# Rows sweep rescheduled: a third transpose buffer, first transposes issued one panel early, and row sums interleaved with high parts on the Scalar engine

A Trainium2 kernel in raw Bass, reviewed for correctness before it was run.

## The reference

~~~python
import numpy as np
import jax
import jax.numpy as jnp
def _softmax(x, axis=-1):
    return jax.nn.softmax(x, axis=axis)
def _gelu(x):
    return jax.nn.gelu(x, approximate=True)
def _silu(x):
    return jax.nn.silu(x)
def _sigmoid(x):
    return jax.nn.sigmoid(x)
def _layernorm(x, axis=-1, eps=1e-05):
    m = jnp.mean(x, axis=axis, keepdims=True)
    v = jnp.var(x, axis=axis, keepdims=True)
    return (x - m) / jnp.sqrt(v + eps)
def _scatter_add(tgt, idx, src, axis=0):
    return tgt.at[idx].add(src)
def _segment_sum(src, seg, n):
    return jax.ops.segment_sum(src, seg, n)
kernel_name = 'mk_adj_resnorm_d1_adj_r2_5ab0a3'
def setup_inputs(seed: int=0):
    np.random.seed(seed)
    _w = jnp.asarray
    def _rec_inputs():
        import jax
        import jax.numpy as jnp
        _gk = jax.random.key(seed)
        x = -0.0002928 + 1 * jax.random.normal(jax.random.fold_in(_gk, 1), (8192, 256), jnp.float32)
        _a = jax.random.bernoulli(jax.random.fold_in(_gk, 2), 0.00195312, (8192, 8192))
        _a = jnp.logical_or(_a, jnp.swapaxes(_a, -1, -2))
        _a = jnp.logical_or(_a, jnp.eye(8192, dtype=bool))
        _af = _a.astype(jnp.float32)
        _af = _af * jax.random.uniform(jax.random.fold_in(_gk, 3), (8192, 8192), jnp.float32, 0.05, 1)
        adj = _af
        return (x, adj)
    x, adj = _rec_inputs()
    def _L0_gnn_setup():
        import jax, jax.numpy as jnp
        import numpy as np
        EPS = 1e-08
        key = jax.random.key(seed)
        k1, k2, k3, k4 = jax.random.split(key, 4)
        N, IN, OUT = (4096, 256, 256)
        x = jax.random.normal(k1, (N, IN), dtype=jnp.float32)
        adj = jax.random.uniform(k2, (N, N), dtype=jnp.float32)
        W = jax.random.normal(k3, (OUT, IN), dtype=jnp.float32) * (1.0 / np.sqrt(IN))
        b = jax.random.normal(k4, (OUT,), dtype=jnp.float32) * 0.01
        return {'x': x, 'adj': adj, 'W': W, 'b': b}
    _L0_gnn_all = _L0_gnn_setup()
    _L0_gnn_in = {k: v for k, v in _L0_gnn_all.items() if k in ('W', 'b')}
    del _L0_gnn_all
    return {'x': x, 'adj': adj, 'L0_gnn_W': _L0_gnn_in['W'], 'L0_gnn_b': _L0_gnn_in['b']}
def reference(x, adj, L0_gnn_W, L0_gnn_b):
    import jax
    import jax.numpy as jnp
    def _L0_gnn_ref(x, adj, W, b):
        import jax, jax.numpy as jnp
        import numpy as np
        EPS = 1e-08
        deg = adj.sum(axis=1)
        dis = (deg + EPS) ** (-0.5)
        a_norm = dis[:, None] * adj * dis[None, :]
        h = a_norm @ x
        return h @ W.T + b
    x = _layernorm(x + _L0_gnn_ref(x, adj, L0_gnn_W, L0_gnn_b), axis=-1)
    return x
_drawn_inputs = setup_inputs
def setup_inputs(seed=0):
    import zlib
    import numpy as np
    out = dict(_drawn_inputs(seed))
    spreads = {}
    factors = {'L0_gnn_b': 6.272}
    for name, (base, spread) in spreads.items():
        noise = np.random.default_rng([zlib.crc32(name.encode()), seed]).standard_normal(out[name].shape)
        drawn = base * np.exp(spread * noise) if base else spread * noise
        out[name] = jnp.asarray(drawn.astype(out[name].dtype))
    for name, factor in factors.items():
        out[name] = (out[name] * factor).astype(out[name].dtype)
    return out
~~~

## The kernel before

This version passed the check below.

~~~python
import concourse.bass as bass
from concourse import mybir
from concourse.alu_op_type import AluOpType as ALU
from contextlib import ExitStack
F32 = mybir.dt.float32
F32R = mybir.dt.float32r
ACT = mybir.ActivationFunctionType
AX_X = mybir.AxisListType.X
P = 128
N = 8192
D = 256
Q = 32
PANELS = N // P
TILES = 8
CHUNKS = PANELS // TILES
GROUPS = CHUNKS
CW = TILES * P
QUARTERS = 4
QW = N // QUARTERS
ROWGROUPS = P // Q
RING = 3
DEG_EPS = 1e-8
NORM_EPS = 1e-5
FIRST_CHUNKS = TILES * sum(range(GROUPS))
FIRST_PANELS = PANELS - TILES
TURN = CHUNKS + 1
FOLD_AFTER = 0
SPREAD_AFTER, SAVE_AFTER, DEGREES_AFTER, Y_AFTER = 0, 1, 2, 5
def dve_rows(g, k):
    return {0: (4, 4, 4, 4, 2, 1, 0, 0), 2: (4, 4, 4, 0, 0, 0, 0, 0)}.get(k, (0,) * GROUPS)[g]
def sums_before(g, k, idle):
    return TILES * sum(dve_rows(j, k) != idle for j in range(g))
LATE_CHUNKS = (7, 4, 5, 6)
def place_of(c):
    return (c, 0) if c < QUARTERS else (LATE_CHUNKS.index(c), 1)
def rows_order(g):
    return {5: [0, 1, 2, 4, 3], 6: [0, 1, 4, 2, 3, 5], 7: [0, 1, 4, 2, 5, 3, 6]}.get(g, list(range(g)))
def split_by(g, k):
    return -(-(k + 1) * g // QUARTERS)
def rows_base(g):
    return TILES * sum(range(g))
def cols_base(g):
    return FIRST_CHUNKS + TILES * TURN * g
def ring_slot(t, period):
    return 1 if period > 1 and period % RING == 1 and t == period - 1 else t % RING
def ring_distances():
    periods = [("rows", g, g) for g in range(1, GROUPS)] + [("cols", g, TURN) for g in range(GROUPS // 2)]
    used, n, found = {}, 0, {}
    for sweep, g, period in periods:
        least = [RING] * period
        for _ in range(TILES):
            for t in range(period):
                slot = ring_slot(t, period)
                least[t] = min(least[t], n - used.get(slot, -RING))
                used[slot] = n
                n += 1
        found[sweep, g] = least
    return found
def gnn_kernel(nc, adj_rows, adj_cols, x, x_t, w_t, bias, out, partial):
    x_panels = x.rearrange("(n p) d -> n p d", p=P)
    out_panels = out.rearrange("(n p) d -> n p d", p=P)
    ctx = ExitStack()
    with ctx:
        def sb(name, shape, dt=F32):
            return ctx.enter_context(nc.sbuf_tensor(name, shape, dt))
        def sem(name):
            return ctx.enter_context(nc.semaphore(name))
        raw = sb("raw", [P, QUARTERS, QW])
        tr = sb("tr", [P, 2, CW])
        hi = sb("hi", [P, RING, CW], F32R)
        lo = sb("lo", [P, RING, CW], F32R)
        y = sb("y", [P, PANELS, 2 * D], F32R)
        wt_sb = sb("wt_sb", [P, 2, D])
        xt_sb = sb("xt_sb", [P, 2, P])
        bias_sb = sb("bias_sb", [P, D])
        same_row = sb("same_row", [P, Q])
        minus_half = sb("minus_half", [P, 1])
        ones = sb("ones", [P, 1])
        sums = sb("sums", [P, 2, QUARTERS, ROWGROUPS])
        row_sum = sb("row_sum", [P, ROWGROUPS])
        spread = sb("spread", [P, ROWGROUPS, Q])
        deg_col = sb("deg_col", [P, 1])
        dis = sb("dis", [P, PANELS])
        spill = sb("spill", [P, D])
        raw_more = sb("raw_more", [P, CW])
        res = tr[:, 0, :].rearrange("p (i j d) -> p i j d", i=2, j=2)
        part = tr[:, 1, :].rearrange("p (i j d) -> p i j d", i=2, j=2)
        z = sb("z", [P, 2, D])
        stats = sb("stats", [P, 6])
        mean_var = sb("mean_var", [P, 2])
        var_eps = sb("var_eps", [P, 1])
        rstd = sb("rstd", [P, 1])
        prod = ctx.enter_context(nc.psum_tensor("prod", [P, 2, 2 * D], F32))
        y_ps = ctx.enter_context(nc.psum_tensor("y_ps", [P, 2 * D], F32))
        deg_ps = ctx.enter_context(nc.psum_tensor("deg_ps", [P, 2 * D], F32))
        unused = ctx.enter_context(nc.psum_tensor("unused", [P, ROWGROUPS, QW // ROWGROUPS], F32))
        rows_in = [sem(f"rows_in{k}") for k in range(QUARTERS)]
        cols_in = [sem(f"cols_in{k}") for k in range(TURN)]
        const_in = sem("const_in")
        xt_in = sem("xt_in")
        res_in = sem("res_in")
        consts_made = sem("consts_made")
        act_summed = [sem(f"act_summed{k}") for k in range(QUARTERS)]
        dve_summed = [sem(f"dve_summed{k}") for k in range(QUARTERS)]
        transposed = sem("transposed")
        hi_done = sem("hi_done")
        lo_done = sem("lo_done")
        chunk_used = sem("chunk_used")
        row_sum_done = sem("row_sum_done")
        spread_done = sem("spread_done")
        fold_done = sem("fold_done")
        deg_done = sem("deg_done")
        dis_done = sem("dis_done")
        y_ps_done = sem("y_ps_done")
        y_hi_done = sem("y_hi_done")
        y_done = sem("y_done")
        half_read = sem("half_read")
        prod_read = sem("prod_read")
        spill_out = sem("spill_out")
        res_done = sem("res_done")
        z_done = sem("z_done")
        stats_done = sem("stats_done")
        mean_var_done = sem("mean_var_done")
        var_done = sem("var_done")
        rstd_done = sem("rstd_done")
        out_done = sem("out_done")
        out_stored = [sem(f"out_stored{j}") for j in range(2)]
        block = ctx.enter_context(nc.Block())
        def wait_apart(eng, semaphore, count):
            eng.compute_val(count)
            eng.wait_ge(consts_made, 3 + ROWGROUPS)
            eng.wait_ge(semaphore, count)
        def raw_chunk(slot):
            return raw[:, slot // 2, slot % 2 * CW:(slot % 2 + 1) * CW] if slot < CHUNKS else raw_more[:, :]
        distances = ring_distances()
        def wait_summed(wait, g, q, k):
            if dve_rows(g, k) < ROWGROUPS:
                wait(act_summed[k], sums_before(g, k, ROWGROUPS) + q + 1)
            if dve_rows(g, k) > 0:
                wait(dve_summed[k], sums_before(g, k, 0) + q + 1)
        def turn_chunk(g, t):
            return (0, g + t) if t < CHUNKS - g else (1, t - 1)
        def turn_panels(g, i):
            return g * TILES + i, (GROUPS - 1 - g) * TILES + i
        def res_loads(g, i):
            return (3 * TILES if g > 0 else 0) + max(g - 1, 0) * 4 * TILES + (4 if g > 0 else 3) * (i + 1)
        @block.sync
        def _(sp):
            def load_quarter(p, k):
                sp.dma_start(raw[:, k, :], adj_rows[p, k, :, :]).then_inc(rows_in[k], 16)
            def wait_quarter_used(g, p, q, k):
                wait_summed(lambda semaphore, count: wait_apart(sp, semaphore, count), g, q, k)
                places = [t for t, c in enumerate(rows_order(g)) if place_of(c)[0] == k]
                if places:
                    wait_apart(sp, transposed, rows_base(g) + q * g + places[-1] + 1)
            for k in range(QUARTERS):
                load_quarter(0, k)
            for g in range(GROUPS):
                last = g == GROUPS - 1
                with sp.Fori(0, TILES - 1 if last else TILES) as q:
                    p = g * TILES + q
                    for k in range(QUARTERS):
                        wait_quarter_used(g, p, q, k)
                        load_quarter(p + 1, k)
            def load_chunk(g, i, t):
                j, c = turn_chunk(g, t)
                sp.dma_start(raw_chunk(t), adj_cols[turn_panels(g, i)[j], c, :, :]).then_inc(cols_in[t], 16)
            def load_res(g, i):
                turn = g * TILES + i
                if not isinstance(turn, int) or turn > 0:
                    wait_apart(sp, res_in, 16 * res_loads(g, i - 1))
                if not isinstance(turn, int) or turn > 1:
                    wait_apart(sp, z_done, 2 * turn - 2)
                for j, p in enumerate(turn_panels(g, i)):
                    sp.dma_start(res[:, i % 2, j, :], x_panels[p, :, :]).then_inc(res_in, 16)
                    if g > 0 or j > 0:
                        sp.dma_start(part[:, i % 2, j, :], partial[p, :, :]).then_inc(res_in, 16)
            load_chunk(0, 0, TURN - 1)
            for t in range(CHUNKS):
                if t % 2 == 0:
                    wait_quarter_used(GROUPS - 1, PANELS - 1, TILES - 1, t // 2)
                load_chunk(0, 0, t)
            sp.wait_ge(lo_done, FIRST_CHUNKS)
            sp.wait_ge(spill_out, 16 * FIRST_PANELS)
            load_res(0, 0)
            def load_turn(g, i):
                for t in range(TURN):
                    wait_apart(sp, lo_done, cols_base(g) + (i - 1) * TURN + t + 1)
                    load_chunk(g, i, t)
                    if t == 2:
                        load_res(g, i)
            load_turn(0, 1)
            for g in range(GROUPS // 2):
                with sp.Fori(2 if g == 0 else 0, TILES) as i:
                    load_turn(g, i)
        @block.gpsimd
        def _(pool):
            pool.dma_start(wt_sb[:, :, :], w_t).then_inc(const_in, 16)
            pool.dma_start(bias_sb[:, :], bias).then_inc(const_in, 16)
            pool.dma_start(xt_sb[:, :, :], x_t[0, :, :, :]).then_inc(xt_in, 16)
            pool.memset(minus_half[:, :], -0.5).then_inc(consts_made, 1)
            pool.memset(ones[:, :], 1.0).then_inc(consts_made, 1)
            pool.memset(same_row[:, :], 0.0).then_inc(consts_made, 1)
            for a in range(ROWGROUPS):
                pool.wait_ge(consts_made, 3 + a)
                pool.affine_select(out=same_row[:, :], in_=same_row[:, :], compare_op=ALU.not_equal, fill=1.0,
                                   base=-Q * a, pattern=[[-1, Q]], channel_multiplier=1).then_inc(consts_made, 1)
            def powers(p):
                wait_apart(pool, deg_done, p + 1)
                pool.tensor_tensor(dis[:, bass.ds(p, 1)], deg_col[:, :], minus_half[:, :], ALU.pow)\
                    .then_inc(dis_done, 1)
            def store_partial(p):
                pool.wait_ge(prod_read, p - TILES + 1)
                pool.dma_start(partial[p, :, :], spill[:, :]).then_inc(spill_out, 16)
            def load_xt(p):
                pool.wait_ge(y_ps_done, p)
                pool.dma_start(xt_sb[:, :, :], x_t[p, :, :, :]).then_inc(xt_in, 16)
            with pool.Fori(1, TILES + 1) as p:
                powers(p - 1)
                load_xt(p)
            with pool.Fori(TILES + 1, PANELS) as p:
                powers(p - 1)
                load_xt(p)
                store_partial(p - 1)
            powers(PANELS - 1)
            store_partial(PANELS - 1)
            def add_bias(g, i):
                wait_apart(pool, res_in, 16 * res_loads(g, i))
                for j in range(2):
                    pool.tensor_tensor(res[:, i % 2, j, :], res[:, i % 2, j, :], bias_sb[:, :], ALU.add)\
                        .then_inc(res_done, 1)
            def finish(g, i):
                for j, p in enumerate(turn_panels(g, i)):
                    done = 2 * (g * TILES + i) + j + 1
                    pool.wait_ge(var_done, done)
                    pool.tensor_tensor(rstd[:, :], var_eps[:, :], minus_half[:, :], ALU.pow).then_inc(rstd_done, 1)
                    pool.wait_ge(out_done, done)
                    pool.dma_start(out_panels[p, :, :], z[:, j, :]).then_inc(out_stored[j], 16)
            for g in range(GROUPS // 2):
                with pool.Fori(0, TILES) as i:
                    add_bias(g, i)
                    finish(g, i)
            for j in range(2):
                pool.wait_ge(out_stored[j], 16 * PANELS // 2)
        @block.scalar
        def _(act):
            def sum_quarter(g, q, k):
                p = g * TILES + q
                act.wait_ge(rows_in[k], 16 * (p + 1))
                before = [j for j in range(k) if dve_rows(g, j) < ROWGROUPS]
                if before:
                    act.wait_ge(act_summed[before[-1]], sums_before(g, before[-1], ROWGROUPS) + q + 1)
                elif not isinstance(p, int) or p > 0:
                    act.wait_ge(act_summed[QUARTERS - 1], p)
                for r in range(dve_rows(g, k), ROWGROUPS):
                    ins = act.activation(unused[:, r, :], raw[:, k, r * QW // ROWGROUPS:(r + 1) * QW // ROWGROUPS],
                                         ACT.Copy, accum_out=sums[:, p % 2, k, r:r + 1])
                ins.then_inc(act_summed[k], 1)
            def high_part(src, n, slot, distance):
                used = n - distance + 1
                if not isinstance(used, int) or used > 0:
                    act.wait_ge(chunk_used, used)
                act.activation(hi[:, slot, :], src, ACT.Copy).then_inc(hi_done, 1)
            def y_high(p):
                act.wait_ge(dis_done, p + 1)
                act.wait_ge(y_ps_done, p + 1)
                act.activation(y[:, p, 0:D], y_ps[:, 0:D], ACT.Copy, scale=dis[:, bass.ds(p, 1)])\
                    .then_inc(y_hi_done, 1)
            def rows_panel(g, q):
                p, n0 = g * TILES + q, rows_base(g) + q * g
                if not isinstance(p, int) or p > 1:
                    act.wait_ge(row_sum_done, p - 1)
                for k in range(QUARTERS):
                    if dve_rows(g, k) < ROWGROUPS:
                        sum_quarter(g, q, k)
                    if g >= QUARTERS and k == QUARTERS - 1:
                        y_high(p - 1)
                    for c in range(split_by(g, k - 1), split_by(g, k)):
                        act.wait_ge(transposed, n0 + c + 1)
                        high_part(tr[:, c % 2, :], n0 + c, ring_slot(c, g), distances["rows", g][c])
                    if g < QUARTERS and k == 2 and (not isinstance(p, int) or p > 0):
                        y_high(p - 1)
            for g in range(GROUPS):
                peeled = {0: 2, 1: 1}.get(g, 0)
                for q in range(peeled):
                    rows_panel(g, q)
                with act.Fori(peeled, TILES) as q:
                    rows_panel(g, q)
            def cols_turn(g, i):
                for t in range(TURN):
                    act.wait_ge(cols_in[t], 16 * (g * TILES + i + 1))
                    high_part(raw_chunk(t), cols_base(g) + i * TURN + t, ring_slot(t, TURN),
                              distances["cols", g][t])
                    if (g, t) == (0, 1) and isinstance(i, int):
                        y_high(PANELS - 1)
            cols_turn(0, 0)
            for g in range(GROUPS // 2):
                with act.Fori(1 if g == 0 else 0, TILES) as i:
                    cols_turn(g, i)
        @block.vector
        def _(dve):
            dve.wait_ge(consts_made, 3 + ROWGROUPS)
            def transpose(g, n0, c):
                split = n0 + c - 1 if c >= 2 else n0
                if not isinstance(split, int) or split > 0:
                    dve.wait_ge(lo_done, split)
                k, half = place_of(rows_order(g)[c])
                blocks = raw[:, k, :].rearrange("p (r t c) -> p t r c", r=ROWGROUPS, c=Q)
                blocks = blocks[:, half * TILES:(half + 1) * TILES]
                dve.transpose(tr[:, c % 2, :].rearrange("p (t r c) -> p t r c", t=TILES, c=Q), blocks)\
                    .then_inc(transposed, 1)
            def low_part(src, n, slot):
                dve.wait_ge(hi_done, n + 1)
                dve.tensor_tensor(lo[:, slot, :], src, hi[:, slot, :].bitcast(F32), ALU.subtract)\
                    .then_inc(lo_done, 1)
            def sum_quarter(g, p, k):
                rows = dve_rows(g, k)
                dve.wait_ge(rows_in[k], 16 * (p + 1))
                dve.tensor_reduce(sums[:, p % 2, k, 0:rows],
                                  raw[:, k, :].rearrange("p (r c) -> p r c", r=ROWGROUPS)[:, 0:rows, :],
                                  AX_X, ALU.add).then_inc(dve_summed[k], 1)
            def spread_sums(g, q):
                p = g * TILES + q
                for k in range(QUARTERS):
                    wait_summed(dve.wait_ge, g, q, k)
                dve.tensor_reduce(row_sum[:, :], sums[:, p % 2, :, :].rearrange("p k r -> p r k"), AX_X, ALU.add)\
                    .then_inc(row_sum_done, 1)
                dve.wait_ge(row_sum_done, p + 1)
                if not isinstance(p, int) or p > 0:
                    dve.wait_ge(fold_done, p)
                dve.tensor_tensor(spread[:, :, :], same_row[:, None, :].to_broadcast([P, ROWGROUPS, Q]),
                                  row_sum[:, :, None].to_broadcast([P, ROWGROUPS, Q]), ALU.mult)\
                    .then_inc(spread_done, 1)
            def degrees(p):
                dve.wait_ge(fold_done, p + 1)
                if not isinstance(p, int) or p > 0:
                    dve.wait_ge(dis_done, p)
                dve.tensor_scalar(deg_col[:, :], deg_ps[:, 0:1], DEG_EPS, None, ALU.add).then_inc(deg_done, 1)
            def y_low(p):
                dve.wait_ge(y_hi_done, p + 1)
                dve.scalar_tensor_tensor(out=y[:, p, D:2 * D], in0=y_ps[:, 0:D], scalar=dis[:, bass.ds(p, 1)],
                                         in1=y[:, p, 0:D].bitcast(F32), op0=ALU.mult, op1=ALU.subtract)\
                    .then_inc(y_done, 1)
            def save_partial(p, chunks):
                m = p - TILES
                dve.wait_ge(chunk_used, chunks)
                if not isinstance(m, int) or m > 0:
                    dve.wait_ge(spill_out, 16 * m)
                dve.tensor_copy(spill[:, :], prod[:, p % 2, D:2 * D]).then_inc(half_read, 1)
                dve.wait_ge(half_read, m + 1)
                dve.tensor_tensor(spill[:, :], prod[:, p % 2, 0:D], spill[:, :], ALU.add).then_inc(prod_read, 1)
            def rows_panel(g, q, with_last, with_partial):
                p, n0 = g * TILES + q, rows_base(g) + q * g
                before = (g - 1, TILES - 1) if isinstance(q, int) and q == 0 else (g, q - 1)
                def next_transpose(c):
                    dve.wait_ge(rows_in[place_of(rows_order(g)[c])[0]], 16 * (p + 1))
                    transpose(g, n0, c)
                if g > 0:
                    next_transpose(0)
                for c in range(max(g, 1)):
                    last = c >= g - 1
                    if c + 1 < g:
                        next_transpose(c + 1)
                    if g > 0:
                        low_part(tr[:, c % 2, :], n0 + c, ring_slot(c, g))
                    if with_last and c == SPREAD_AFTER:
                        spread_sums(*before)
                    if c == 0 and dve_rows(g, 0) > 0:
                        sum_quarter(g, p, 0)
                    if with_partial and (c == SAVE_AFTER or last and c < SAVE_AFTER):
                        save_partial(p - 1, n0)
                    if with_last and (c == DEGREES_AFTER or last and c < DEGREES_AFTER):
                        degrees(p - 1)
                    if with_last and (c == Y_AFTER or last and c < Y_AFTER):
                        y_low(p - 1)
                    if last and dve_rows(g, 2) > 0:
                        sum_quarter(g, p, 2)
            for g in range(GROUPS):
                peeled = 2 if g <= 1 else 1
                for q in range(peeled):
                    rows_panel(g, q, with_last=g + q > 0, with_partial=g * TILES + q > TILES)
                with dve.Fori(peeled, TILES) as q:
                    rows_panel(g, q, with_last=True, with_partial=g > 0)
            spread_sums(GROUPS - 1, TILES - 1)
            def add_up(g, i, j):
                p, seq = turn_panels(g, i)[j], 2 * (g * TILES + i) + j
                m = FIRST_PANELS + seq
                chunks = cols_base(g) + i * TURN + (CHUNKS - g if j == 0 else TURN)
                ours = part[:, i % 2, j, :]
                dve.wait_ge(chunk_used, chunks)
                dve.wait_ge(res_done, seq + 1)
                if g > 0 or not isinstance(i, int) or i > 0:
                    dve.wait_ge(out_stored[j], 16 * (g * TILES + i))
                if g > 0 or j > 0:
                    dve.tensor_tensor(ours, prod[:, j, D:2 * D], ours, ALU.add).then_inc(half_read, 1)
                else:
                    dve.tensor_copy(ours, prod[:, j, D:2 * D]).then_inc(half_read, 1)
                dve.wait_ge(half_read, m + 1)
                dve.tensor_tensor(ours, prod[:, j, 0:D], ours, ALU.add).then_inc(prod_read, 1)
                dve.wait_ge(prod_read, m + 1)
                dve.scalar_tensor_tensor(out=z[:, j, :], in0=ours, scalar=dis[:, bass.ds(p, 1)],
                                         in1=res[:, i % 2, j, :], op0=ALU.mult, op1=ALU.add).then_inc(z_done, 1)
                wait_apart(dve, z_done, seq + 1)
                dve.bn_stats(stats[:, :], z[:, j, :]).then_inc(stats_done, 1)
                wait_apart(dve, stats_done, seq + 1)
                dve.bn_aggr(mean_var[:, :], stats[:, :]).then_inc(mean_var_done, 1)
                dve.wait_ge(mean_var_done, seq + 1)
                dve.tensor_scalar(var_eps[:, :], mean_var[:, 1:2], NORM_EPS, None, ALU.add).then_inc(var_done, 1)
            def normalise(g, i, j):
                dve.wait_ge(rstd_done, 2 * (g * TILES + i) + j + 1)
                dve.tensor_scalar(z[:, j, :], z[:, j, :], mean_var[:, 0:1], rstd[:, :], ALU.subtract, ALU.mult)\
                    .then_inc(out_done, 1)
            def finish(g, i, t, before):
                for (of_g, of_i), place in ((before, t + TURN), ((g, i), t)):
                    for j in range(2):
                        end = CHUNKS - of_g if j == 0 else TURN
                        if of_i is not None and place == end + 1 + j:
                            add_up(of_g, of_i, j)
                        if of_i is not None and place == end + 2 + j:
                            normalise(of_g, of_i, j)
            def cols_turn(g, i, before):
                for t in range(TURN):
                    low_part(raw_chunk(t), cols_base(g) + i * TURN + t, ring_slot(t, TURN))
                    finish(g, i, t, before)
                    if before[1] is None:
                        if t == 0:
                            degrees(PANELS - 1)
                        if t == 1:
                            save_partial(PANELS - 1, FIRST_CHUNKS)
                        if t == 3:
                            y_low(PANELS - 1)
            for g in range(GROUPS // 2):
                cols_turn(g, 0, (g - 1, TILES - 1) if g > 0 else (0, None))
                if g == 0:
                    cols_turn(0, 1, (0, 0))
                with dve.Fori(2 if g == 0 else 1, TILES) as i:
                    cols_turn(g, i, (g, i - 1))
            for j, step in ((1, add_up), (1, normalise)):
                step(GROUPS // 2 - 1, TILES - 1, j)
        @block.tensor
        def _(pe):
            def fold_sums(p):
                pe.wait_ge(spread_done, p + 1)
                if not isinstance(p, int) or p > 0:
                    pe.wait_ge(deg_done, p)
                pe.matmul(deg_ps[:, 0:1], spread[:, :, :].rearrange("p r c -> p (r c)"), ones[:, :],
                          start=True, stop=True).then_inc(fold_done, 1)
            def x_w(p):
                pe.wait_ge(xt_in, 16 * (p + 1))
                if not isinstance(p, int) or p > 0:
                    pe.wait_ge(y_done, p)
                for h in range(2):
                    ins = pe.matmul(y_ps[:, 0:D], xt_sb[:, h, :], wt_sb[:, h, :], start=h == 0, stop=h == 1)
                ins.then_inc(y_ps_done, 1)
            def multiply(bank, n, slot, c, first, last):
                pe.wait_ge(lo_done, n + 1)
                for t in range(TILES):
                    tile = c * TILES + t
                    cols = slice(t * P, (t + 1) * P)
                    def by_high(stop):
                        return pe.matmul(prod[:, bank, :], hi[:, slot, cols], y[:, tile, :],
                                         start=first and t == 0, stop=stop)
                    def by_low():
                        return pe.matmul(prod[:, bank, D:2 * D], lo[:, slot, cols], y[:, tile, 0:D],
                                         start=False, stop=False)
                    if t < TILES - 1:
                        by_high(False)
                        by_low()
                    else:
                        by_low()
                        by_high(last).then_inc(chunk_used, 1)
            def rows_panel(g, q, with_last):
                p, n0 = g * TILES + q, rows_base(g) + q * g
                m = p - TILES
                if with_last and g <= 1:
                    fold_sums(p - 1)
                    x_w(p - 1)
                if g > 0 and (not isinstance(m, int) or m > 1):
                    pe.wait_ge(prod_read, m - 1)
                for t, c in enumerate(rows_order(g)):
                    if c == g - 1:
                        pe.wait_ge(y_done, TILES * g)
                    multiply(p % 2, n0 + t, ring_slot(t, g), c, t == 0, t == g - 1)
                    if g > 1 and t == FOLD_AFTER:
                        fold_sums(p - 1)
                        x_w(p - 1)
            pe.wait_ge(const_in, 32)
            for g in range(GROUPS):
                peeled = 2 if g <= 1 else 0
                for q in range(peeled):
                    rows_panel(g, q, with_last=g + q > 0)
                with pe.Fori(peeled, TILES) as q:
                    rows_panel(g, q, with_last=True)
            fold_sums(PANELS - 1)
            x_w(PANELS - 1)
            for g in range(GROUPS // 2):
                with pe.Fori(0, TILES) as i:
                    for t in range(TURN):
                        j, c = turn_chunk(g, t)
                        if t in (0, CHUNKS - g):
                            pe.wait_ge(prod_read, FIRST_PANELS + 2 * (g * TILES + i) + j - 1)
                        if c == CHUNKS - 1:
                            pe.wait_ge(y_done, PANELS)
                        multiply(j, cols_base(g) + i * TURN + t, ring_slot(t, TURN), c,
                                 t in (0, CHUNKS - g), c == CHUNKS - 1)
def kernel(x, adj, L0_gnn_W, L0_gnn_b):
    import numpy as _np
    import concourse.bacc as _bacc
    from concourse import mybir as _mybir
    from concourse.bass_utils import run_bass_kernel_spmd as _run
    x, adj, w, b = (_np.asarray(a) for a in (x, adj, L0_gnn_W, L0_gnn_b))
    arrays = {
        "adj_rows": _np.ascontiguousarray(_np.stack([
            adj.reshape(PANELS, ROWGROUPS, Q, CHUNKS, TILES, ROWGROUPS, Q)[:, :, :, chunks]
            for chunks in (list(range(QUARTERS)), list(LATE_CHUNKS))
        ]).transpose(1, 4, 6, 3, 2, 0, 5, 7)).reshape(PANELS, QUARTERS, P, QW),
        "adj_cols": _np.ascontiguousarray(
            adj.reshape(PANELS, P, CHUNKS, TILES, P).transpose(0, 2, 4, 3, 1)
        ).reshape(PANELS, CHUNKS, P, CW),
        "x": _np.ascontiguousarray(x),
        "x_t": _np.ascontiguousarray(x.reshape(PANELS, P, 2, P).transpose(0, 3, 2, 1)),
        "w_t": _np.ascontiguousarray(w.reshape(D, 2, P).transpose(2, 1, 0)),
        "bias": _np.ascontiguousarray(_np.broadcast_to(b, (P, D))),
    }
    nc = _bacc.Bacc("TRN2", target_bir_lowering=False, num_devices=1)
    f32 = _mybir.dt.float32
    ins = {k: nc.dram_tensor(k, a.shape, f32, kind="ExternalInput").ap() for k, a in arrays.items()}
    out = nc.dram_tensor("out", (N, D), f32, kind="ExternalOutput").ap()
    partial = nc.dram_tensor("partial", (PANELS, P, D), f32).ap()
    gnn_kernel(nc, out=out, partial=partial, **ins)
    r = _run(nc, [arrays], core_ids=[0])
    return r.results[0]["out"]
~~~

## The change

The change keeps the Scalar and Vector engines from waiting on each other during the rows sweep. Transposed chunks now rotate through three buffers (`tr[:, 0]`, `tr[:, 1]` and `raw_more`, idle until the column sweep), and the Vector engine issues each panel's first transpose at the end of the previous panel. The Scalar engine spreads its high parts evenly among the single-row-group sums instead of clustering them by quarter. `y_low` moves to the end of the panel, the first Vector sum moves to the start, and the ninth column chunk is loaded only once `raw_more` is free.

~~~diff
--- before.py
+++ after.py
@@ -24,9 +24,9 @@
 FIRST_CHUNKS = TILES * sum(range(GROUPS))
 FIRST_PANELS = PANELS - TILES
 TURN = CHUNKS + 1
 FOLD_AFTER = 0
-SPREAD_AFTER, SAVE_AFTER, DEGREES_AFTER, Y_AFTER = 0, 1, 2, 5
+SPREAD_AFTER, SAVE_AFTER, DEGREES_AFTER = 0, 1, 2
 def dve_rows(g, k):
     return {0: (4, 4, 4, 4, 2, 1, 0, 0), 2: (4, 4, 4, 0, 0, 0, 0, 0)}.get(k, (0,) * GROUPS)[g]
 def sums_before(g, k, idle):
     return TILES * sum(dve_rows(j, k) != idle for j in range(g))
@@ -34,10 +34,8 @@
 def place_of(c):
     return (c, 0) if c < QUARTERS else (LATE_CHUNKS.index(c), 1)
 def rows_order(g):
     return {5: [0, 1, 2, 4, 3], 6: [0, 1, 4, 2, 3, 5], 7: [0, 1, 4, 2, 5, 3, 6]}.get(g, list(range(g)))
-def split_by(g, k):
-    return -(-(k + 1) * g // QUARTERS)
 def rows_base(g):
     return TILES * sum(range(g))
 def cols_base(g):
     return FIRST_CHUNKS + TILES * TURN * g
@@ -66,8 +64,9 @@
         def sem(name):
             return ctx.enter_context(nc.semaphore(name))
         raw = sb("raw", [P, QUARTERS, QW])
         tr = sb("tr", [P, 2, CW])
+        raw_more = sb("raw_more", [P, CW])
         hi = sb("hi", [P, RING, CW], F32R)
         lo = sb("lo", [P, RING, CW], F32R)
         y = sb("y", [P, PANELS, 2 * D], F32R)
         wt_sb = sb("wt_sb", [P, 2, D])
@@ -81,9 +80,8 @@
         spread = sb("spread", [P, ROWGROUPS, Q])
         deg_col = sb("deg_col", [P, 1])
         dis = sb("dis", [P, PANELS])
         spill = sb("spill", [P, D])
-        raw_more = sb("raw_more", [P, CW])
         res = tr[:, 0, :].rearrange("p (i j d) -> p i j d", i=2, j=2)
         part = tr[:, 1, :].rearrange("p (i j d) -> p i j d", i=2, j=2)
         z = sb("z", [P, 2, D])
         stats = sb("stats", [P, 6])
@@ -131,8 +129,11 @@
             eng.wait_ge(consts_made, 3 + ROWGROUPS)
             eng.wait_ge(semaphore, count)
         def raw_chunk(slot):
             return raw[:, slot // 2, slot % 2 * CW:(slot % 2 + 1) * CW] if slot < CHUNKS else raw_more[:, :]
+        def tr_slot(c, g):
+            slot = ring_slot(c, g)
+            return tr[:, slot, :] if slot < 2 else raw_more[:, :]
         distances = ring_distances()
         def wait_summed(wait, g, q, k):
             if dve_rows(g, k) < ROWGROUPS:
                 wait(act_summed[k], sums_before(g, k, ROWGROUPS) + q + 1)
@@ -174,14 +175,14 @@
                 for j, p in enumerate(turn_panels(g, i)):
                     sp.dma_start(res[:, i % 2, j, :], x_panels[p, :, :]).then_inc(res_in, 16)
                     if g > 0 or j > 0:
                         sp.dma_start(part[:, i % 2, j, :], partial[p, :, :]).then_inc(res_in, 16)
-            load_chunk(0, 0, TURN - 1)
             for t in range(CHUNKS):
                 if t % 2 == 0:
                     wait_quarter_used(GROUPS - 1, PANELS - 1, TILES - 1, t // 2)
                 load_chunk(0, 0, t)
             sp.wait_ge(lo_done, FIRST_CHUNKS)
+            load_chunk(0, 0, TURN - 1)
             sp.wait_ge(spill_out, 16 * FIRST_PANELS)
             load_res(0, 0)
             def load_turn(g, i):
                 for t in range(TURN):
@@ -243,20 +244,21 @@
             for j in range(2):
                 pool.wait_ge(out_stored[j], 16 * PANELS // 2)
         @block.scalar
         def _(act):
-            def sum_quarter(g, q, k):
+            def sum_rows(g, q, k, r):
                 p = g * TILES + q
-                act.wait_ge(rows_in[k], 16 * (p + 1))
-                before = [j for j in range(k) if dve_rows(g, j) < ROWGROUPS]
-                if before:
-                    act.wait_ge(act_summed[before[-1]], sums_before(g, before[-1], ROWGROUPS) + q + 1)
-                elif not isinstance(p, int) or p > 0:
-                    act.wait_ge(act_summed[QUARTERS - 1], p)
-                for r in range(dve_rows(g, k), ROWGROUPS):
-                    ins = act.activation(unused[:, r, :], raw[:, k, r * QW // ROWGROUPS:(r + 1) * QW // ROWGROUPS],
-                                         ACT.Copy, accum_out=sums[:, p % 2, k, r:r + 1])
-                ins.then_inc(act_summed[k], 1)
+                if r == dve_rows(g, k):
+                    act.wait_ge(rows_in[k], 16 * (p + 1))
+                    before = [j for j in range(k) if dve_rows(g, j) < ROWGROUPS]
+                    if before:
+                        act.wait_ge(act_summed[before[-1]], sums_before(g, before[-1], ROWGROUPS) + q + 1)
+                    elif not isinstance(p, int) or p > 0:
+                        act.wait_ge(act_summed[QUARTERS - 1], p)
+                ins = act.activation(unused[:, r, :], raw[:, k, r * QW // ROWGROUPS:(r + 1) * QW // ROWGROUPS],
+                                     ACT.Copy, accum_out=sums[:, p % 2, k, r:r + 1])
+                if r == ROWGROUPS - 1:
+                    ins.then_inc(act_summed[k], 1)
             def high_part(src, n, slot, distance):
                 used = n - distance + 1
                 if not isinstance(used, int) or used > 0:
                     act.wait_ge(chunk_used, used)
@@ -269,18 +271,20 @@
             def rows_panel(g, q):
                 p, n0 = g * TILES + q, rows_base(g) + q * g
                 if not isinstance(p, int) or p > 1:
                     act.wait_ge(row_sum_done, p - 1)
-                for k in range(QUARTERS):
-                    if dve_rows(g, k) < ROWGROUPS:
-                        sum_quarter(g, q, k)
-                    if g >= QUARTERS and k == QUARTERS - 1:
+                ours = [(k, r) for k in range(QUARTERS) for r in range(dve_rows(g, k), ROWGROUPS)]
+                c = 0
+                for at, (k, r) in enumerate(ours):
+                    while c < g and c * len(ours) <= at * g:
+                        if g >= QUARTERS and c == g - 1:
+                            y_high(p - 1)
+                        act.wait_ge(transposed, n0 + c + 1)
+                        high_part(tr_slot(c, g), n0 + c, ring_slot(c, g), distances["rows", g][c])
+                        c += 1
+                    if g < QUARTERS and (k, r) == (QUARTERS - 1, 0) and (not isinstance(p, int) or p > 0):
                         y_high(p - 1)
-                    for c in range(split_by(g, k - 1), split_by(g, k)):
-                        act.wait_ge(transposed, n0 + c + 1)
-                        high_part(tr[:, c % 2, :], n0 + c, ring_slot(c, g), distances["rows", g][c])
-                    if g < QUARTERS and k == 2 and (not isinstance(p, int) or p > 0):
-                        y_high(p - 1)
+                    sum_rows(g, q, k, r)
             for g in range(GROUPS):
                 peeled = {0: 2, 1: 1}.get(g, 0)
                 for q in range(peeled):
                     rows_panel(g, q)
@@ -299,16 +303,17 @@
                     cols_turn(g, i)
         @block.vector
         def _(dve):
             dve.wait_ge(consts_made, 3 + ROWGROUPS)
-            def transpose(g, n0, c):
-                split = n0 + c - 1 if c >= 2 else n0
+            def transpose(g, p, n, c):
+                k, half = place_of(rows_order(g)[c])
+                dve.wait_ge(rows_in[k], 16 * (p + 1))
+                split = n - 1 if g > 1 and not (g == 2 and isinstance(n, int) and n == rows_base(2)) else n
                 if not isinstance(split, int) or split > 0:
                     dve.wait_ge(lo_done, split)
-                k, half = place_of(rows_order(g)[c])
                 blocks = raw[:, k, :].rearrange("p (r t c) -> p t r c", r=ROWGROUPS, c=Q)
                 blocks = blocks[:, half * TILES:(half + 1) * TILES]
-                dve.transpose(tr[:, c % 2, :].rearrange("p (t r c) -> p t r c", t=TILES, c=Q), blocks)\
+                dve.transpose(tr_slot(c, g).rearrange("p (t r c) -> p t r c", t=TILES, c=Q), blocks)\
                     .then_inc(transposed, 1)
             def low_part(src, n, slot):
                 dve.wait_ge(hi_done, n + 1)
                 dve.tensor_tensor(lo[:, slot, :], src, hi[:, slot, :].bitcast(F32), ALU.subtract)\
@@ -348,40 +353,40 @@
                     dve.wait_ge(spill_out, 16 * m)
                 dve.tensor_copy(spill[:, :], prod[:, p % 2, D:2 * D]).then_inc(half_read, 1)
                 dve.wait_ge(half_read, m + 1)
                 dve.tensor_tensor(spill[:, :], prod[:, p % 2, 0:D], spill[:, :], ALU.add).then_inc(prod_read, 1)
-            def rows_panel(g, q, with_last, with_partial):
+            def rows_panel(g, q, with_last, with_partial, next_g):
                 p, n0 = g * TILES + q, rows_base(g) + q * g
                 before = (g - 1, TILES - 1) if isinstance(q, int) and q == 0 else (g, q - 1)
-                def next_transpose(c):
-                    dve.wait_ge(rows_in[place_of(rows_order(g)[c])[0]], 16 * (p + 1))
-                    transpose(g, n0, c)
-                if g > 0:
-                    next_transpose(0)
+                if dve_rows(g, 0) > 0:
+                    sum_quarter(g, p, 0)
                 for c in range(max(g, 1)):
                     last = c >= g - 1
-                    if c + 1 < g:
-                        next_transpose(c + 1)
+                    if not last:
+                        transpose(g, p, n0 + c + 1, c + 1)
+                    elif next_g and g > 1:
+                        transpose(next_g, p + 1, n0 + g, 0)
                     if g > 0:
-                        low_part(tr[:, c % 2, :], n0 + c, ring_slot(c, g))
+                        low_part(tr_slot(c, g), n0 + c, ring_slot(c, g))
+                    if next_g and g <= 1:
+                        transpose(next_g, p + 1, n0 + g, 0)
                     if with_last and c == SPREAD_AFTER:
                         spread_sums(*before)
-                    if c == 0 and dve_rows(g, 0) > 0:
-                        sum_quarter(g, p, 0)
                     if with_partial and (c == SAVE_AFTER or last and c < SAVE_AFTER):
                         save_partial(p - 1, n0)
                     if with_last and (c == DEGREES_AFTER or last and c < DEGREES_AFTER):
                         degrees(p - 1)
-                    if with_last and (c == Y_AFTER or last and c < Y_AFTER):
-                        y_low(p - 1)
-                    if last and dve_rows(g, 2) > 0:
-                        sum_quarter(g, p, 2)
+                if with_last:
+                    y_low(p - 1)
+                if dve_rows(g, 2) > 0:
+                    sum_quarter(g, p, 2)
             for g in range(GROUPS):
                 peeled = 2 if g <= 1 else 1
                 for q in range(peeled):
-                    rows_panel(g, q, with_last=g + q > 0, with_partial=g * TILES + q > TILES)
-                with dve.Fori(peeled, TILES) as q:
-                    rows_panel(g, q, with_last=True, with_partial=g > 0)
+                    rows_panel(g, q, with_last=g + q > 0, with_partial=g * TILES + q > TILES, next_g=g)
+                with dve.Fori(peeled, TILES - 1) as q:
+                    rows_panel(g, q, with_last=True, with_partial=g > 0, next_g=g)
+                rows_panel(g, TILES - 1, with_last=True, with_partial=g > 0, next_g=(g + 1) % GROUPS)
             spread_sums(GROUPS - 1, TILES - 1)
             def add_up(g, i, j):
                 p, seq = turn_panels(g, i)[j], 2 * (g * TILES + i) + j
                 m = FIRST_PANELS + seq
~~~

## The check

The check is the build for the chip, then a run in the instruction-level simulator with its race detector on. The run must end, and the outputs must be finite and agree with the reference within bounds. The ways it can end:

A. it passes
B. a data race: two accesses to the same memory (SBUF, PSUM or DRAM) that nothing orders, a PSUM bank conflict among them
C. a semaphore race: a wait that different increments can meet, or an increment or clear that is not ordered with a wait and can change what the wait sees
D. deadlock or hang: instructions wait on each other for ever, whether the build finds the cycle, the simulator stops, or the run times out
E. NaN or inf turns up in an output or on the way
F. wrong values: finite, but they differ from the reference by more than the check allows
G. a read of memory that was never written or still holds another tile's data, or an access out of bounds
H. the build refuses the kernel: no space, an operand or instruction that the hardware rules do not allow, or a check of the builder such as low-precision accumulation
I. the chip stops the program with an error

## The review, before the run

**Transpose buffers (least trusted).** `tr_slot` follows `ring_slot`. The Vector engine writes a slot; the Scalar `high_part` and Vector `low_part` read it. `low_part` n waits `hi_done` n+1, so `lo_done >= n-1` frees chunks up to n-2. Transpose n may therefore wait for only n-1 if chunk n-1 is in another slot.
- Slots for g=2..7 are 01, 012, 0121, 01201, 012012, 0120121. Neighbours always differ, and no panel ends on slot 0, so the next panel's first chunk is safe.
- g=1 always uses slot 0 and takes `split = n`.
- The 1→2 step is n = 0+7+1 = 8 = `rows_base(2)`. It is an int because the last panel is peeled, so it also takes `split = n`. For g<=1 the transpose follows `low_part`, so it does not wait on itself.

**Counts.** Panel (0,7) issues chunk 0. Each later panel issues its chunks 1..g-1, then n0+g for the next panel. At q=7, n0+g = `rows_base(g+1)`. `(g + 1) % GROUPS` is 0 after g=7, so nothing is issued for panel 64. The total is 224, in order of n, matching `transposed >= n0 + c + 1` on Scalar and the SP's place counts.

**Raw quarters.** The early transpose waits `rows_in[0] >= 16*(p+2)`. SP reloads that quarter only after the sums and `transposed` for its panel, so one load per semaphore is in flight.

**Deadlock from the early wait.** Loading (p+1, 0) needs panel p-1 entirely used and quarter 0 of panel p used.
- For g<=3 Vector sums all of quarter 0, and `sum_quarter(g, p, 0)` now runs first in the panel.
- For g=4..7 Scalar finishes quarter 0 by `at` = 1, 2, 3, 3. That needs at most high part 1, whose transpose was issued at c=0.
- For panel p-1, `y_high(p-2)` needs `degrees(p-2)`, which Vector already issued in panel p-1.
- At g=0, panel 7, quarter 2 of panel 6 was summed at the end of Vector's panel 6.

**Deadlock from late `y_low`.** In panel 8g, PE waits `y_done >= 8g` at the position of chunk g-1, while `y_low(8g-1)` now follows every low part.
- g=7: the last high part is slot 1, distance 2, needing `chunk_used >= n0+5`; PE blocks only at t=6.
- g=5: PE blocks at t=3, and high part 4 needs only n0+2.
- g=4: high part 3 needs n0+2, and PE blocks at t=3.
- g=6: high part 5 needs n0+3, and PE blocks at t=5.
- g=1..3 need no more than the earlier chunks. `fold_sums` and `x_w` precede the blocking multiply in every group.

**Scalar interleave.** `c * len(ours) <= at * g` reaches c = g-1 whenever g <= len, and the lengths are 8, 8, 12, 14, 15, 16, 16 for g=1..7. Before the last high part, `y_high(p-1)` for g>=4 needs `degrees` at c=2, issued earlier. For g<4 it comes at (3, 0), always in the list, after the last high part. The quarter waits remain at `r == dve_rows(g, k)`, so `unused` banks and `act_summed` counts are unchanged.

**`sums`.** Vector writes half `p % 2` earlier now. Its last reader, `spread_sums` for p-2, was waited on through `row_sum_done` in panel p-1.

**`raw_more`, `res`, `part`.** `load_chunk(0, 0, TURN - 1)` follows `sp.wait_ge(lo_done, FIRST_CHUNKS)`, so all 224 readers are finished. It precedes the `spill_out` wait. That wait needs only `save_partial(63)` at t=1 of the column sweep, fed by chunks already loaded.

**PSUM.** `y_ps` stays held by `y_done` before the next `x_w`; `prod`, `deg_ps` and their waits are unchanged.

**Build and numerics.** SBUF size is the same. `Y_AFTER` and `split_by` have no remaining users. The rearranges act on equal [128, 1024] views, and the arithmetic and sum grouping do not change.

Chances: A 88, B 3, C 1, D 4, E 0.5, F 1.5, G 0.5, H 1.3, I 0.2.

Forecast: A

## The result

The version passed the check.

## Why

The build and the simulator run, with its race detector on, accepted this version. No run with a part left out is shown, so the reasons below rest on the code.

**Three transpose slots.** `ring_slot` gives 0 for g=1, and 01, 012, 0121, 01201, 012012, 0120121 for g=2..7. Among the chunks of g=2..7 neighbours always differ, also across panels. `lo_done >= n-1` says that low parts up to chunk n-2 are done. Each of those waited for its high part with `dve.wait_ge(hi_done, n + 1)`. So when transpose n writes its slot, only chunk n-1 can still have a reader, and it lies elsewhere. Plain `t % RING` would end the g=4 and g=7 panels on slot 0, where the next panel begins. Its transpose could then overwrite chunk n-1 before the high part had read it.

**The exceptions.** For g=1, and for chunk 8 = `rows_base(2)`, `split` is n, since chunk n-1 shares slot 0. That transpose stands after `low_part` (`if next_g and g <= 1`). Standing before it, the Vector engine would wait for an increment that it issues later, and would hang.

**The early wait.** `transpose(next_g, p + 1, ...)` waits for `rows_in[0]` of panel p+1. SP loads that quarter only after panel p-1 is wholly used and quarter 0 of panel p is summed.
- For g=0..3 the Vector engine makes that sum itself, now first in the panel. In its old place it would stand behind the early transpose in panel 7 and in the g=1 panels. The transpose would wait for SP, SP for `dve_summed[0]`, and that for an instruction behind the transpose.
- For g=6 and 7 the Scalar engine issues high part 1 before it finishes quarter 0. Its distance is 2 at both (at g=6 through the join from g=5, whose last chunk is on slot 1, since `ring_distances` keeps the least), so it needs `chunk_used` of n0. The last of those chunks belong to panel p-1, whose low parts and `y_low(p - 2)` the Vector engine has already issued.

**The end.** `next_g=(g + 1) % GROUPS` is 0 after g=7, so no transpose follows panel 63. With 8 there, the wait would be 16*65 = 1040, while 64 loads give only 1024.

**`y_low` at the panel's end.** In panel 8g PE waits `y_done >= 8g` at chunk g-1. The remaining high parts need only chunks before that point. At g=7 the last needs n0+5 and PE stops at t=6. At g=5 it needs n0+2 and PE stops at t=3.

**`raw_more`.** `load_chunk(0, 0, TURN - 1)` now follows `sp.wait_ge(lo_done, FIRST_CHUNKS)`, so the high and low parts of all 224 chunks have read theirs. In its old place, before the last panel's quarter waits, the DMA could overwrite a slot-2 chunk still in use.

**Sums.** The Vector engine writes `sums` half `p % 2` earlier than before. Its last reader, the reduction for p-2, was waited for in panel p-1 by `dve.wait_ge(row_sum_done, p + 1)`, with p-2 as its p. The added operands and their grouping are unchanged.

The evidence does not settle whether the new order is faster. The broken variants named here were not run.

## On a chip

The pass gives no timing on a chip, so the gain from the new order is open; nothing shown measures it. The Trainium skill's VectorE page says that issue order on that engine does not by itself make a read after a write safe; in the changed code the slot reuses checked here wait on `lo_done` and `hi_done`, but no chip run is shown.

## The review in hindsight

The forecast was right. Two steps decided it: listing the slot sequences for every g, which shows that only g=1 and the 1→2 step need the full count, and following the early `rows_in[0]` wait back through SP to whoever sums quarter 0.

There is one real gap. For g=4..7 the review closed that wait with "That needs at most high part 1, whose transpose was issued at c=0." A high part also waits on `chunk_used`, and the review did not count that. At g=6 and 7 the distance is 2, so high part 1 needs every chunk of panel p-1 multiplied, and in panels 48 and 56 that passes through the `y_done` wait. It holds, because `y_low(47)` and `y_low(55)` are issued at the end of Vector panels 48 and 56, before the early transposes of panels 49 and 57. Likewise, for `y_high(p-2)` the review named `degrees(p-2)` but not `y_ps_done`, which comes from `x_w(p - 2)` and needs `y_low(p - 3)`, issued a panel earlier.

## What to carry to other kernels

When a change issues work one trip early on an in-order engine, follow its new wait back to every producer and check that none stands behind it on the same engine. When buffers rotate by a slot function, write out the sequence for each period, the joins between trips and periods included, and compare each reuse with the count waited for. When a buffer gains a second use, find every older writer of it, and when first trips are issued ahead, check what the last trip asks for.
